# A change to a kernel

A Trainium2 kernel in raw Bass. Each change is traced through the code before it is run; then its result is given, and at the end why.

## The inputs

From the reference program:

~~~python
kernel_name = 'mk_perceiver_d1_seqx_r4_4cc269'
~~~

The reference program's inputs, by name, type and shape:

~~~text
x: float32 [8, 64, 512]
ctx_2048: float32 [8, 1601, 512]
L0_xattn_ln_w: float32 [512]
L0_xattn_ln_b: float32 [512]
L0_xattn_wq: float32 [2048, 512]
L0_xattn_wq_scale: float32 []
L0_xattn_q_in_scale: float32 [512]
L0_xattn_wqx: float32 [2048, 512]
L0_xattn_wqx_scale: float32 []
L0_xattn_qx_in_scale: float32 [512]
L0_xattn_wk: float32 [1024, 512]
L0_xattn_wk_scale: float32 []
L0_xattn_k_in_scale: float32 [512]
L0_xattn_wv: float32 [1024, 512]
L0_xattn_wv_scale: float32 []
L0_xattn_v_in_scale: float32 [512]
L0_xattn_w_kv_x: float32 [2048, 512]
L0_xattn_qln_w: float32 [128]
L0_xattn_qln_b: float32 [128]
L0_xattn_kln_w: float32 [128]
L0_xattn_kln_b: float32 [128]
L0_xattn_qxln_w: float32 [128]
L0_xattn_qxln_b: float32 [128]
L0_xattn_kxln_w: float32 [128]
L0_xattn_kxln_b: float32 [128]
L0_xattn_wproj: float32 [512, 4096]
L0_xattn_proj_w_scale: float32 []
L0_xattn_proj_in_scale: float32 []
L0_xattn_proj_smooth: float32 [4096]
L0_attn_w_qkv: float32 [512, 8192]
L0_attn_w_z: float32 [512, 4096]
L0_attn_w_b: float32 [512, 32]
L0_attn_w_a: float32 [512, 32]
L0_attn_conv_w: float32 [8192, 4]
L0_attn_dt_bias: float32 [32]
L0_attn_a_log: float32 [32]
L0_attn_norm_w: float32 [128]
L0_attn_w_out: float32 [4096, 512]
L0_ffn_gate_w: float32 [8, 512]
L0_ffn_w1: float32 [8, 1024, 512]
L0_ffn_w2: float32 [8, 512, 1024]
L0_ffn_w3: float32 [8, 1024, 512]
~~~

## The kernel

This version passes the check below. Parts that the changes do not touch are left out, as marked.

~~~python
import numpy as np
import concourse.bass as bass
from concourse import mybir
from contextlib import ExitStack
fp32 = mybir.dt.float32
f32r = mybir.dt.float32r
bf16 = mybir.dt.bfloat16
u16 = mybir.dt.uint16
ALU = mybir.AluOpType
ACT = mybir.ActivationFunctionType
AX = mybir.AxisListType
NB, SC, D = 8, 1601, 512
# ... lines 13 to 15 left out
       "smooth": 32, "conv": 64, "norm_w": 320}
NVEC = 321
ROW = {"dt_bias": 0, "a_log": 32, "wq": 64, "wqx": 65, "wk": 66, "wv": 67, "pin": 68, "pw": 69}
# ... lines 19 to 25 stand in the diff
    def __init__(self, sem):
        self.sem, self.n = sem, 0
    def __call__(self, instruction):
# ... lines 29 to 31 left out
class Again:
    def __init__(self, sem, base):
        self.sem, self.base = sem, base
    def at(self, n):
        return self.sem, self.base + n
def program(nc, x_in, vec_in, row_in, const_in, wattn_in, wk_in, wv_in, ctxt_in, ctxr_in, ctxn_in, wproj_in,
            wqkv_in, wz_in, wba_in, wout_in, gate_in, route_in, spare_in, moe_in, out):
    top = ExitStack()
    with top:
        def sem(name):
            return top.enter_context(nc.semaphore(name))
# ... lines 43 to 69 left out
        def bank(i, n=1):
            return ps[:, 512 * i:512 * (i + n)]
        def three(pe, dst, lh, ll, rh, rl, first, last):
            pe.matmul(dst, lh, rh, start=first, stop=False)
            pe.matmul(dst, lh, rl, start=False, stop=False)
            return pe.matmul(dst, ll, rh, start=False, stop=last)
        dv_step, ac_step, pe_step = sem("dv_step"), sem("ac_step"), sem("pe_step")
# ... lines 77 to 83 stand in the diff
        whf = sb12("whf", [128, 4096], f32r)
        wlf = sb12("wlf", [128, 4096], f32r)
        wv, wkh, wkl = (z.rearrange("p (c n) -> p c n", c=4) for z in (wvf[:, :], whf[:, :], wlf[:, :]))
# ... lines 87 to 122 left out
        def s1_sp(sp):
            sp.dma_start(x0[:, :, :], x_in.rearrange("(t p) d -> p t d", p=128)).then_inc(d_x, 16)
            sp.dma_start(vec[:, :], vec_in[:, 0:65]).then_inc(d_vec, 16)
            sp.dma_start(row[:, :], row_in[:, 0:70]).then_inc(d_row, 16)
# ... lines 127 to 138 left out
        def layer_norm_dv(dv, n):
# ... lines 140 to 145 left out
            dv.tensor_scalar(nv[:, :, 0], mv[:, :, 0, 1], 1e-5, None, ALU.add).then_inc(ln_var, 1)
            dv.wait_ge(ln_rs, n + 1)
            for i in range(4):
                dv.tensor_scalar(x0[:, i, :], x0[:, i, :], mv[:, i, 0, 0:1], rs[:, i, 0:1],
                                 ALU.subtract, ALU.mult).then_inc(ln_done, 1)
# ... lines 151 to 156 left out
        def quantize_x_dv(dv, k, part, t):
# ... lines 158 to 166 left out
            dv.tensor_tensor(xq[:, k % 2, :, :], tq1[:, :, :], mb1[:, :, :], ALU.subtract).then_inc(quant_x, 1)
            return t
        def s1_dv(dv):
# ... lines 170 to 176 left out
            for c in range(4):
                dv.wait_ge(x_turned, c + 1)
                dv.tensor_scalar(lnT[:, c, :], bank(c), vec[:, c:c + 1], vec[:, 4 + c:5 + c],
                                 ALU.mult, ALU.add).then_inc(lnT_done, 1)
# ... lines 181 to 186 left out
            for j in range(12):
                s, b0 = j % 2, 4 * (j % 2)
                wsc = row[:, 64 + KIND[j]:65 + KIND[j]]
                if KIND[j] < 3:
# ... lines 191 to 202 left out
                    dv.tensor_scalar(nv1[:, s, :], nv1[:, s, :], 1e-5, None, ALU.add).then_inc(hn_var, 1)
# ... lines 204 to 225 left out
        def split_weight_ac(ac, j):
            s, kind = j % 2, KIND[j]
            ac.wait_ge(d_w[s], 16 * (j // 2 + 1))
            for c in range(4):
                t = cs(ac.activation(wraw[:, s, c, :], wraw[:, s, c, :], ACT.Copy,
                                     scale=vec[:, 8 + 4 * kind + c:9 + 4 * kind + c]))
# ... lines 232 to 234 left out
            ac.activation(wh[:, s, :, :], wraw[:, s, :, :], ACT.Copy).then_inc(w_high, 1)
        def s1_ac(ac):
# ... lines 237 to 243 left out
            for j in range(12):
# ... lines 245 to 247 left out
                if j + 1 >= 10 and j + 1 < 12:
                    g0, b1 = 4 * (j + 1 - 10), 4 * ((j + 1) % 2)
                    for i in range(4):
                        ac.wait_ge(proj, 4 * (j + 1) + i + 1)
                        ac.activation(vv[:, i, g0:g0 + 4, :], bank(b1 + i).rearrange("p (g d) -> p g d", g=4), ACT.Copy,
                                      scale=row[:, 67:68]).then_inc(vv_out, 1)
# ... lines 254 to 281 left out
        def split_weight_po(po, j):
            s = j % 2
            po.wait_ge(w_high, j + 1)
            po.tensor_tensor(wl[:, s, :, :], wraw[:, s, :, :], wh[:, s, :, :].bitcast(fp32),
                             ALU.subtract).then_inc(w_split, 1)
# ... lines 287 to 424 left out
        def self_max_dv(dv, i):
# ... lines 426 to 432 left out
            dv.tensor_tensor(pm[:, s, :, :].rearrange("p (g b) t -> p g b t", g=8), S,
                             am_.unsqueeze(3).to_broadcast([128, 8, 2, 64]), ALU.subtract).then_inc(self_sub, 1)
# ... lines 435 to 443 left out
        def split_ctxt_dv(dv, n):
            w = TILES[n % 13][1]
            dv.wait_ge(ct_high, n + 1)
            dv.tensor_tensor(ctl[:, n % 2, :, 0:w], ctr[:, n % 3, :, 0:w], cth[:, n % 2, :, 0:w].bitcast(fp32),
                             ALU.subtract).then_inc(ct_low, 1)
        def split_ctxt_ac(ac, n):
# ... lines 450 to 453 left out
            ac.activation(cth[:, n % 2, :, 0:w], ctr[:, n % 3, :, 0:w], ACT.Copy).then_inc(ct_high, 1)
        def s1b_dv(dv):
# ... lines 456 to 458 left out
            for i in range(4):
# ... lines 460 to 466 left out
                dv.tensor_tensor(wkl[:, i, :], wv[:, i, :], wkh[:, i, :].bitcast(fp32), ALU.subtract).then_inc(wk_low, 1)
# ... lines 468 to 472 left out
        def self_exp_ac(ac, i):
            ac.wait_ge(self_sub, i + 1)
            ac.activation(pm[:, i % 2, :, :], pm[:, i % 2, :, :], ACT.Exp, scale=SCALE).then_inc(self_exp, 1)
        def s1b_ac(ac):
            self_exp_ac(ac, 0)
            for i in range(4):
# ... lines 479 to 483 left out
                ac.activation(pT[:, :, :].rearrange("p g i -> p (g i)"), bank(4, 2), ACT.Copy).then_inc(self_pT, 1)
# ... lines 485 to 487 left out
                ac.activation(co[:, 0, :], bank(4, 2), ACT.Copy).then_inc(self_co[0], 1)
                if i == 0:
                    ac.wait_ge(d_wv, 16)
                ac.activation(wkh[:, i, :], wv[:, i, :], ACT.Copy).then_inc(wk_high, 1)
# ... lines 492 to 495 left out
        kn_ac, kn_dv, k_turned, k_out = sem("kn_ac"), sem("kn_dv"), sem("k_turned"), sem("k_out")
        scored, neg_max, p_exp, p_turned = sem("scored"), sem("neg_max"), sem("p_exp"), sem("p_turned")
# ... lines 498 to 508 left out
        def qb_load(sp, b):
            if b > 0:
                sp.wait_ge(scored, 16 * b)
# ... lines 512 to 516 left out
        def s3_sp(sp):
# ... lines 518 to 523 left out
            for k in range(4):
                rows = min(512, 128 * NBLK - 512 * k)
                sp.dma_start(xs_d[512 * k:512 * k + rows, 0:512], x_in[0:rows, :]).then_inc(d_x0, 16)
            sp.dma_start(xs_d[:, 512:ROWW], spare_in).then_inc(d_x0, 16)
# ... lines 528 to 581 left out
        def kx_turn_pe(pe, n):
# ... lines 583 to 587 left out
            for p in range(2):
# ... lines 589 to 592 left out
                else:
                    pe.wait_ge(k_out, 2 * (n - 1) + p + 1)
                for g in range(4):
                    f = pe.transpose(bank(4 + p)[:, 128 * g:128 * g + w], src[0:w, 4 * p + g, :], ident[0:w, 0:w])
                f.then_inc(k_turned, 1)
        def score_pe(pe, b, g, w):
# ... lines 599 to 609 left out
            if g == 0:
                pe.wait_ge(k_out, 2 * (13 * b + min(4 * w + 3, 12)) + 2)
            o, width = 512 * w, min(512, SC - 512 * w)
            f = pe.matmul(ps[:, o:o + width], qb[:, g, :], kf[:, g, o:o + width], start=True, stop=True)
            if w >= 2:
                f.then_inc(scored, 1)
        def p_turn_pe(pe, b, g, parts):
            m, s = 8 * b + g, g % 2
            for w in parts:
# ... lines 619 to 624 left out
                else:
                    pe.wait_ge(k_out, 2 * (13 * b + 12) + w + 1)
# ... lines 627 to 697 left out
        def kx_stats_dv(dv, n):
# ... lines 699 to 708 left out
            dv.tensor_scalar(nv[0:w, s, :], mv[0:w, s, :, 1], 1e-5, None, ALU.add).then_inc(kx_var, 1)
        def kn_free(eng, n):
            b, i = divmod(n, 13)
            if i == 0 and b > 0:
                eng.wait_ge(k_turned, 2 * (n - 13) + 2)
            elif i == 1 and b > 0:
                eng.wait_ge(k_turned, 2 * (n - 2) + 2)
                eng.wait_ge(p_turned, 32 * b - 4)
            elif i > 1:
                eng.wait_ge(k_turned, 2 * (n - 1) + 2)
# ... lines 719 to 731 left out
        def split_ctxn_dv(dv, n):
# ... lines 733 to 735 left out
            dv.tensor_tensor(cnl[0:w, i, :], cnr[0:w, n % 2, :], cnh[0:w, i, :].bitcast(fp32),
                             ALU.subtract).then_inc(cn_low, 1)
        def softmax_dv(dv, b, g):
            m, s = 8 * b + g, g % 2
            dv.wait_ge(scored, 2 * m + 2)
# ... lines 741 to 747 left out
        def p_low_dv(dv, b, g, parts):
            m = 8 * b + g
            for w in parts:
# ... lines 751 to 754 left out
                dv.tensor_tensor(ptl[0:n, 4 * w:4 * w + q, :], src, pth[0:n, 4 * w:4 * w + q, :].bitcast(fp32),
                                 ALU.subtract).then_inc(p_low, 1)
        def s3_dv(dv):
# ... lines 758 to 765 left out
            for b in range(NB):
# ... lines 767 to 778 left out
                dv.wait_ge(scored, 16 * b + 1)
                dv.tensor_reduce(mx[:, 0:1], ps[:, 0:1536], AX.X, ALU.max)
                dv.wait_ge(scored, 16 * b + 2)
# ... lines 782 to 807 left out
        def kx_norm_ac(ac, n):
# ... lines 809 to 814 left out
            for g in range(4):
                f = ac.activation(dst[0:w, g, :], src[:, 128 * g:128 * g + 128], ACT.Identity,
                                  scale=rs[0:w, s, g:g + 1], bias=nmr[0:w, s, g:g + 1])
            f.then_inc(kn_ac, 1)
        def k_out_ac(ac, n):
# ... lines 820 to 823 left out
            for p in range(2):
                ac.wait_ge(k_turned, 2 * n + p + 1)
                ac.activation(kf[:, 4 * p:4 * p + 4, o:o + w], bank(4 + p).rearrange("p (g t) -> p g t", g=4)[:, :, 0:w],
                              ACT.Identity, scale=vec[:, 30:31], bias=vec[:, 31:32]).then_inc(k_out, 1)
        def split_ctxn_ac(ac, n):
# ... lines 829 to 833 left out
            ac.activation(cnh[0:w, i, :], cnr[0:w, n % 2, :], ACT.Copy).then_inc(cn_high, 1)
        def p_exp_ac(ac, b, g):
            m, s = 8 * b + g, g % 2
            ac.wait_ge(neg_max, m + 1)
            if g == 0:
                ac.wait_ge(k_turned, 2 * (13 * b + 12) + 2)
# ... lines 840 to 845 left out
        def p_high_ac(ac, b, g, parts):
            m = 8 * b + g
            for w in parts:
# ... lines 849 to 854 left out
                ac.activation(pth[0:n, 4 * w:4 * w + q, :], src, ACT.Copy).then_inc(p_high, 1)
        def pcT_ac(ac, m):
# ... lines 857 to 859 left out
            ac.activation(pcT[:, :, :].rearrange("p c i -> p (c i)"), bank(7), ACT.Copy).then_inc(pcT_out, 1)
        def xo_ac(ac, m):
# ... lines 862 to 865 left out
            ac.activation(xo[:, s, :], bank(7)[:, 0:128], ACT.Copy).then_inc(xo_out, 1)
# ... lines 867 to 946 left out
        def s4_ac(ac):
            for j in range(8):
# ... lines 949 to 957 left out
                ac.activation(pwh[:, j % 2, :, :], pw[:, j % 3, :, :], ACT.Copy).then_inc(pw_high, 1)
        def s4_po(po):
            for j in range(8):
                po.wait_ge(pw_high, j + 1)
                po.tensor_tensor(pwl[:, j % 2, :, :], pw[:, j % 3, :, :], pwh[:, j % 2, :, :].bitcast(fp32),
                                 ALU.subtract).then_inc(pw_split, 1)
# ... lines 964 to 981 left out
        def res_first_dv(dv, i, t):
# ... lines 983 to 987 left out
            dv.tensor_scalar(nv[:, i, 0:1], mv[:, i, 0, 1:2], 1e-5, None, ALU.add).then_inc(res_var, 1)
        def res_second_dv(dv, n, i, xn):
            dv.wait_ge(res_rs, 4 * n + i + 1)
            dv.tensor_scalar(xn[:, i, :], x[:, i, :], mv[:, i, 0, 0:1], rs[:, i, 0:1],
                             ALU.subtract, ALU.mult).then_inc(res_norm, 1)
# ... lines 993 to 1005 left out
        def halves_ac(ac, n, xh):
            for c in range(4):
                ac.wait_ge(res_turned, 4 * n + (4 if c == 0 else c + 1))
                ac.activation(xh[:, c, :], bank(c), ACT.Copy).then_inc(half_high, 1)
        def halves_dv(dv, n, xh, xl):
            for c in range(4):
                dv.wait_ge(half_high, 4 * n + c + 1)
                dv.tensor_tensor(xl[:, c, :], bank(c), xh[:, c, :].bitcast(fp32), ALU.subtract).then_inc(half_low, 1)
        xn4 = ca[:, 2, :, :]
        def s4_dv(dv):
            for j in range(8):
# ... lines 1017 to 1023 left out
                dv.tensor_tensor(cq[:, j % 2, :, :], tq3[:, :, :], mb3[:, :, :], ALU.subtract).then_inc(cat_q, 1)
# ... lines 1025 to 1071 left out
        sq_out, sq_sum, vb_out = sem("sq_out"), sem("sq_sum"), sem("vb_out")
# ... lines 1073 to 1094 left out
        def qkv_split_ac(ac, c):
# ... lines 1096 to 1098 left out
            ac.activation(wqh[:, c % 4, :, :], wr[:, c % 3, :, :], ACT.Copy).then_inc(qkv_high, 1)
        def s5_ac(ac):
            halves_ac(ac, 0, xh)
            ac.wait_ge(d_wba, 16)
            ac.activation(wbah[:, :, :], wba[:, :, :], ACT.Copy).then_inc(wba_high, 1)
            ac.wait_ge(ba_done, 1)
            ac.activation(baT[0:64, :], bank(4)[0:64, :], ACT.Copy).then_inc(baT_out, 1)
            ba = bank(3)[:, 0:256].rearrange("p (i h) -> p i h", i=4)
            ac.wait_ge(ba_turned, 1)
            ac.activation(u0[:, :, :], ba[:, :, 0:32], ACT.Exp, scale=-1.0).then_inc(gate_exp, 1)
# ... lines 1109 to 1116 left out
            for c in range(67):
# ... lines 1118 to 1123 left out
                if c >= 3 and c - 3 < 32:
                    k = c - 3
                    ac.wait_ge(cv_turned, k + 1)
                    if k >= 2:
                        ac.wait_ge(sq_sum, k - 1)
                    ac.activation(sq[:, k % 2, :], bank(6 + k % 2), ACT.Square).then_inc(sq_out, 1)
                if c == 37:
                    ac.wait_ge(sq_sum, 32)
# ... lines 1132 to 1136 left out
                    ac.activation(gT[:, 1, :], bank(5)[:, 128:256], ACT.Copy).then_inc(gT_out, 1)
                if c < 64:
# ... lines 1139 to 1143 left out
                    ac.activation(cv[:, c % 6, :], bank(c % 3), ACT.Copy, scale=cw[:, 4 * c + 3:4 * c + 4]).then_inc(tap0, 1)
        def s5_po(po):
            for c in range(64):
                po.wait_ge(qkv_high, c + 1)
                po.tensor_tensor(wql[:, c % 4, :, :], wr[:, c % 3, :, :], wqh[:, c % 4, :, :].bitcast(fp32),
                                 ALU.subtract).then_inc(qkv_split, 1)
        def s5_pe(pe):
# ... lines 1151 to 1161 left out
            for c in range(67):
                if c >= 3:
# ... lines 1164 to 1170 left out
                    elif k - 2 < 32:
                        pe.wait_ge(sq_out, k - 1)
                    else:
                        pe.wait_ge(vb_out, k - 2 - 32 + 1)
# ... lines 1175 to 1189 left out
        def s5_dv(dv):
            halves_dv(dv, 0, xh, xl)
            dv.wait_ge(wba_high, 1)
            dv.tensor_tensor(wbal[:, :, :], wba[:, :, :], wbah[:, :, :].bitcast(fp32), ALU.subtract).then_inc(wba_low, 1)
# ... lines 1194 to 1198 left out
            dv.tensor_tensor(u1[:, :, :], ba[:, :, 32:64], row[:, 0:32].unsqueeze(1).to_broadcast([128, 4, 32]),
                             ALU.add).then_inc(gate_add, 1)
# ... lines 1201 to 1209 left out
            for c in range(67):
                if c >= 3:
                    k = c - 3
                    w = k % 2
                    if k < 32:
                        dv.wait_ge(sq_out, k + 1)
                        dv.tensor_reduce(ssq[:, k, :], sq[:, w, :].rearrange("p (i d) -> p i d", i=4), AX.X, ALU.add).then_inc(sq_sum, 1)
                    else:
# ... lines 1218 to 1220 left out
                        dv.tensor_tensor(vb[:, :, k - 32, :], bank(6 + w).rearrange("p (i d) -> p i d", i=4),
                                         beta[:, :, k - 32:k - 31].to_broadcast([128, 4, 128]), ALU.mult).then_inc(vb_out, 1)
# ... lines 1223 to 1328 left out
        def s6_sp(sp):
            sp.wait_ge(d_gt, 16)
            sp.wait_ge(vb_out, 32)
# ... lines 1332 to 1360 left out
        def s6_pe(pe):
# ... lines 1362 to 1364 left out
            pe.wait_ge(vb_out, 32)
# ... lines 1366 to 1409 left out
        def s6_po(po):
            for step, i, k in delta_order():
                if step == "build":
# ... lines 1413 to 1415 left out
                    po.tensor_tensor(g, g, negm.unsqueeze(1).to_broadcast([128, 4, 128]), ALU.add).then_inc(g_masked.sem, 1)
                    po.wait_ge(*kqs_out.at(n + 1))
                    po.tensor_tensor(pair(b), pair(b), kq_of(n, 0), ALU.mult).then_inc(b_scaled.sem, 1)
        def s6_ac(ac):
# ... lines 1420 to 1422 left out
            ac.wait_ge(vb_out, 32)
            for step, i, k in delta_order():
# ... lines 1425 to 1450 left out
                elif step == "apply0":
                    for a in range(2):
# ... lines 1453 to 1456 left out
                        ac.activation(wa[:, a, :], bank(4 + 2 * a), ACT.Copy).then_inc(apA_out.sem, 1)
                elif step == "apply1":
                    for a in range(2):
                        ac.wait_ge(*apC.at(8 * i + 2 * k + a + 1))
                        ac.activation(wa[:, a, :], bank(4 + 2 * a), ACT.Copy).then_inc(apC_out.sem, 1)
        def s6_dv(dv):
# ... lines 1463 to 1466 left out
            for step, i, k in delta_order():
# ... lines 1468 to 1500 left out
                elif step == "apply1":
                    for a in range(2):
                        lot = 2 * k + a
                        dv.wait_ge(*apB.at(8 * i + lot + 1))
                        dv.tensor_tensor(wa[:, a, :], bank(5 + 2 * a), vb[:, i, 4 * lot:4 * lot + 4, :].rearrange("p h d -> p (h d)"),
                                         ALU.add).then_inc(apB_out.sem, 1)
# ... lines 1507 to 1530 left out
        d_zr, d_or, z_high = Again(d_co[1], 64), Again(d_qx[0], 64), Again(self_s, 4)
        z_low, o_high, o_low = Again(self_sub, 4), Again(self_exp, 4), Again(self_p, 4)
        sqr_out, sqr_sum, ms_out = Again(self_turned, 4), Again(self_pT, 4), Again(self_o, 8)
        rms_out, gate_done, sz_out = Again(wk_high, 4), Again(wk_low, 4), Again(kx_done, 104)
        og_out, og_turned, ot_high = Again(kx_var, 104), Again(kx_rs, 104), Again(kx_nm, 104)
        ot_low, out_done = Again(kn_ac, 104), Again(kn_dv, 104)
        def z_load(sp, j):
            if j > 0:
                sp.wait_ge(*z_low.at(j))
            sp.dma_start(zr[:, :, :], wz_in[j]).then_inc(d_zr.sem, 16)
            if j > 0:
                sp.wait_ge(*o_low.at(j))
            sp.dma_start(orw[:, :, :], wout_in[4 * j:4 * j + 4].rearrange("c p n -> p c n")).then_inc(d_or.sem, 16)
# ... lines 1544 to 1550 stand in the diff
            ac.wait_ge(*d_zr.at(16 * (j + 1)))
            if j >= 2:
                ac.wait_ge(*gate_done.at(4 * j - 4))
            ac.activation(zh[:, s, :, :], zr[:, :, :], ACT.Copy).then_inc(z_high.sem, 1)
# ... lines 1555 to 1557 left out
            ac.activation(oh[:, s, :, :], orw[:, :, :], ACT.Copy).then_inc(o_high.sem, 1)
        def split_z_dv(dv, j):
            s = j % 2
            dv.wait_ge(*z_high.at(j + 1))
            dv.tensor_tensor(zl[:, s, :, :], zr[:, :, :], zh[:, s, :, :].bitcast(fp32), ALU.subtract).then_inc(z_low.sem, 1)
        def split_o_po(po, j):
            s = j % 2
            po.wait_ge(*o_high.at(j + 1))
            po.tensor_tensor(ol[:, s, :, :], orw[:, :, :], oh[:, s, :, :].bitcast(fp32), ALU.subtract).then_inc(o_low.sem, 1)
# ... lines 1567 to 1571 left out
        def head_mean_dv(dv, n):
# ... lines 1573 to 1576 left out
            dv.tensor_reduce(ms[:, s, :], sqr[:, s, :].rearrange("p (h d) -> p h d", h=4), AX.X, ALU.add).then_inc(sqr_sum.sem, 1)
            dv.wait_ge(*sqr_sum.at(n + 1))
            dv.tensor_scalar(ms[:, s, :], ms[:, s, :], 1.0 / 128.0, 1e-6, ALU.mult, ALU.add).then_inc(ms_out.sem, 1)
# ... lines 1580 to 1615 left out
        def s7_ac(ac):
# ... lines 1617 to 1620 left out
            for n in range(33):
# ... lines 1622 to 1630 left out
                if n >= 1:
# ... lines 1632 to 1635 left out
                    ac.activation(oth[:, k % 2, :], bank(6 + k % 2), ACT.Copy, scale=vec[:, 64:65]).then_inc(ot_high.sem, 1)
# ... lines 1637 to 1645 left out
        def s7_dv(dv):
# ... lines 1647 to 1650 left out
            for n in range(33):
# ... lines 1652 to 1665 left out
                if n >= 1:
                    k = n - 1
                    dv.wait_ge(*ot_high.at(k + 1))
                    dv.scalar_tensor_tensor(otl[:, k % 2, :], bank(6 + k % 2), vec[:, 64:65], oth[:, k % 2, :].bitcast(fp32),
                                            ALU.mult, ALU.subtract).then_inc(ot_low.sem, 1)
            for i in range(4):
                dv.wait_ge(*out_done.at(29 + i))
                t = vs(dv.tensor_tensor(x[:, i, :], bank(i), x[:, i, :], ALU.add))
                res_first_dv(dv, i, t)
                if i == 0:
                    dv.wait_ge(*gate_done.at(32))
# ... lines 1677 to 1683 stand in the diff
        xn = xn8[:, :, 0:512]
        mr = sb8("mr", [128, RAW, 2048])
        mh = sb8("mh", [128, 6, 2048], f32r)
        ml = sb8("ml", [128, 6, 2048], f32r)
        yh, yl = (z[:, 5, :].rearrange("p (c t) -> p c t", c=4) for z in (mh, ml))
        xs = sb8("xs", [128, 2, ROWW])
        xTh = sb8("xTh", [128, 2, 4, 128], f32r)
        xTl = sb8("xTl", [128, 2, 4, 128], f32r)
        sl = sb8("sl", [128, 2, 512])
# ... lines 1693 to 1707 stand in the diff
        sel2 = sb8("sel2", [128, 4, 2, 8])
        nblk = sb8("nblk", [128, 8])
        base = sb8("base", [128, 8])
# ... lines 1711 to 1713 left out
        posi = sb8("posi", [128, 4, 2], mybir.dt.int32)
        cmpj = sb8("cmpj", [128, NBLK, 8])
        ebf = sb8("ebf", [128, NBLK])
        ebi = sb8("ebi", [128, NBLK], mybir.dt.int32)
        wf = sb8("wf", [128, 4, 8])
        wsum = sb8("wsum", [128, 4])
# ... lines 1720 to 1741 stand in the diff
        def chunk_consumed(eng, q):
# ... lines 1743 to 1753 stand in the diff
            if j >= 2:
                sp.wait_ge(*xs_turned.at(j - 1))
                sp.wait_ge(*row_kept.at(j - 1))
            sp.dma_start(xs[:, j % 2, :], xs_d[128 * j:128 * j + 128, :]).then_inc(d_xs[j % 2], 16)
# ... lines 1758 to 1775 stand in the diff
                    chunk_low(sp, q - RAW)
                sp.dma_start(mr[:, q % RAW, :], moe_in[bass.ds(expert[j] * 6 + (3 * (u % 2) + k), 1), :, :].rearrange("a p n -> (a p) n")
# ... lines 1778 to 1786 stand in the diff
                po.wait_ge(d_acc, 16 * j)
            po.indirect_dma_start(out, bass.IndirectOffsetOnAxis(ap=token[:, j:j + 1], axis=0), yo[:, j % 2, :], None,
                                  bounds_check=511, oob_is_err=False, compute_op=ALU.add).then_inc(d_acc, 16)
        def s8_po(po):
            po.wait_ge(*pos_out.at(1))
            po.wait_ge(*tagged.at(2))
            po.wait_ge(res_norm, 8)
            po.wait_ge(d_x0, 80)
            for i in range(4):
# ... lines 1796 to 1807 stand in the diff
            j, s = u // 2, u % 2
            q = SLOT[u, k]
            chunk_low(pe, q)
# ... lines 1811 to 1817 left out
            for c in range(4):
                f = three(pe, bank(2 * s + k), xTh[:, j % 2, c, :], xTl[:, j % 2, c, :],
                          mh[:, q % 6, 512 * c:512 * c + 512], ml[:, q % 6, 512 * c:512 * c + 512], c == 0, c == 3)
# ... lines 1821 to 1828 left out
        def xs_turn_pe(pe, j):
            pe.wait_ge(d_xs[j % 2], 16 * (j // 2 + 1))
# ... lines 1831 to 1835 left out
        def down_pe(pe, u):
# ... lines 1837 to 1840 left out
            if s == 0 and j > 0:
                pe.wait_ge(*y_out.at(j))
# ... lines 1843 to 1845 left out
            f.then_inc(down_done.sem, 1)
        def s8_pe(pe):
# ... lines 1848 to 1857 left out
            pe.wait_ge(d_rt, 16)
            pe.matmul(bank(5)[:, 64:96], rt[:, 0:128], sel[:, :, :].rearrange("p i k -> p (i k)"), start=True, stop=False)
            pe.matmul(bank(5)[:, 64:96], rt[:, 128:256], before[:, :, :].rearrange("p i k -> p (i k)"), start=False, stop=True)
            pe.matmul(bank(5)[:, 96:104], rt[:, 128:256], total[:, :], start=True, stop=True).then_inc(ranked.sem, 1)
# ... lines 1862 to 1873 left out
        def chunk_high_ac(ac, q):
            ac.wait_ge(d_mr[q % RAW], 16 * (q // RAW + 1))
# ... lines 1876 to 1879 left out
            ac.activation(mh[:, q % 6, :], mr[:, q % RAW, :], ACT.Copy).then_inc(mo_high.sem, 1)
# ... lines 1881 to 1885 left out
        def h_high_ac(ac, u):
            ac.wait_ge(*h_turned.at(u + 1))
            if u >= 2:
                ac.wait_ge(*down_done.at(u - 1))
            ac.activation(hh[:, u % 2, :, :].rearrange("p c t -> p (c t)"), bank(4 + u % 2), ACT.Copy).then_inc(h_high.sem, 1)
        def xT_high_ac(ac, j):
            ac.wait_ge(*xs_turned.at(j + 1))
# ... lines 1893 to 1898 stand in the diff
            ac.activation(gwh[:, :, :], gw[:, :, :], ACT.Copy).then_inc(gw_high.sem, 1)
            ac.activation(warm[:, :], gw[:, 0, :], ACT.Exp)
            ac.wait_ge(*lg_done.at(1))
            ac.activation(lgT[0:8, :], bank(4)[0:8, :], ACT.Copy).then_inc(lgT_out.sem, 1)
            ac.wait_ge(*lg_sub.at(1))
            ac.activation(pb[:, :, :], pb[:, :, :], ACT.Exp).then_inc(lg_exp.sem, 1)
            ac.activation(warm[:, :], gw[:, 0, :], ACT.Silu)
# ... lines 1906 to 1915 stand in the diff
                for q in range(3 * u + 2, 3 * u + 5):
# ... lines 1917 to 1925 stand in the diff
                             hh[:, u % 2, :, :].rearrange("p c t -> p (c t)").bitcast(fp32), ALU.subtract).then_inc(h_low.sem, 1)
        def h_mul_dv(dv, u):
            dv.wait_ge(*h_silu.at(u + 1))
            dv.wait_ge(*up3_done.at(u + 1))
            dv.tensor_tensor(sl[:, u % 2, :], bank(2 * (u % 2) + 1), sl[:, u % 2, :], ALU.mult).then_inc(h_mul.sem, 1)
        def xT_low_dv(dv, j):
# ... lines 1932 to 1949 stand in the diff
            dv.wait_ge(*gw_high.at(1))
            dv.tensor_tensor(gwl[:, :, :], gw[:, :, :], gwh[:, :, :].bitcast(fp32), ALU.subtract).then_inc(gw_low.sem, 1)
            lg = bank(5)[:, 0:32].rearrange("p (i k) -> p i k", i=4)
            dv.wait_ge(*lg_turned.at(1))
            t = vs(dv.tensor_reduce(m8[:, :], lg, AX.X, ALU.max))
            dv.wait_ge(dv_step, t)
            dv.tensor_tensor(pb[:, :, :], lg, over8(m8[:, :]), ALU.subtract).then_inc(lg_sub.sem, 1)
            dv.wait_ge(*lg_exp.at(1))
            t = vs(dv.tensor_reduce(wsum[:, :], pb[:, :, :], AX.X, ALU.add))
# ... lines 1959 to 1963 left out
            dv.wait_ge(d_later, 16)
# ... lines 1965 to 1979 left out
            for i in range(4):
                dv.wait_ge(dv_step, t_none if i == 0 else t)
                nxt = before[:, i + 1, :] if i < 3 else total[:, :]
                f = dv.tensor_tensor(nxt, before[:, i, :], sel[:, i, :], ALU.add)
# ... lines 1984 to 1986 left out
            for k in range(2):
                vs(dv.tensor_scalar(sel2[:, :, k, :], cnt[:, :, :], float(k), None, ALU.is_equal))
            t = vs(dv.tensor_tensor(wf[:, :, :], pb[:, :, :], sel[:, :, :], ALU.mult))
            dv.wait_ge(dv_step, t)
            t = vs(dv.tensor_reduce(wsum[:, :], wf[:, :, :], AX.X, ALU.add))
# ... lines 1992 to 1998 stand in the diff
            rank = bank(5)[:, 64:96].rearrange("p (i k) -> p i k", i=4)
            t = vs(dv.tensor_tensor(cmp0[:, 0, :, 0:4], bank(5)[:, 96:104].unsqueeze(2).to_broadcast([128, 8, 4]),
                                    rt[:, 256:260].unsqueeze(1).to_broadcast([128, 8, 4]), ALU.is_gt))
            dv.wait_ge(dv_step, t)
            t = vs(dv.tensor_reduce(nblk[:, :], cmp0[:, 0, :, 0:4], AX.X, ALU.add))
            dv.wait_ge(dv_step, t)
            t = vs(dv.tensor_tensor(cmp1[:, 0, :, :], nblk[:, :].unsqueeze(1).to_broadcast([128, 8, 8]), later[:, :, :], ALU.mult))
            dv.wait_ge(dv_step, t)
            t = vs(dv.tensor_reduce(base[:, :], cmp1[:, 0, :, :], AX.X, ALU.add))
            dv.wait_ge(dv_step, t)
            t = vs(dv.scalar_tensor_tensor(slot[:, :, :], base[:, :].unsqueeze(1).to_broadcast([128, 4, 8]), 128.0, rank,
                                           ALU.mult, ALU.add))
            t_end = vs(dv.tensor_tensor(nblk[:, :], base[:, :], nblk[:, :], ALU.add))
            dv.wait_ge(dv_step, t)
            t = vs(dv.tensor_tensor(pick[:, :, :, :], slot[:, :, :].unsqueeze(2).to_broadcast([128, 4, 2, 8]),
                                    sel2[:, :, :, :], ALU.mult))
            dv.wait_ge(dv_step, t)
            t = vs(dv.tensor_reduce(posf[:, :, :], pick[:, :, :, :], AX.X, ALU.add))
# ... lines 2017 to 2019 left out
            t = vs(dv.tensor_tensor(cmpj[:, :, :], nblk[:, :].unsqueeze(1).to_broadcast([128, NBLK, 8]),
                                    rt[:, 272:272 + NBLK].unsqueeze(2).to_broadcast([128, NBLK, 8]), ALU.is_le))
            dv.wait_ge(dv_step, t)
# ... lines 2023 to 2052 stand in the diff
            s1_sp(sp)
            s1b_sp(sp)
            s3_sp(sp)
# ... lines 2056 to 2105 left out
def layout(inputs):
    a = {k: np.asarray(v) for k, v in inputs.items()}
    X = {k[9:]: v for k, v in a.items() if k.startswith("L0_xattn_")}
# ... lines 2109 to 2117 left out
    row = np.concatenate([A["dt_bias"], A["a_log"]] + [X[k].reshape(1) for k in (
        "wq_scale", "wqx_scale", "wk_scale", "wv_scale", "proj_in_scale", "proj_w_scale")] +
        [np.tril(np.ones((8, 8), np.float32), -1).reshape(64)])
    row = np.broadcast_to(row, (128, NROW))
    k, i = np.arange(128)[:, None], np.arange(128)[None, :]
    upper = (k // 64 == i // 64) & (k <= i)
    const = np.stack([np.eye(128), upper, np.where(upper, 0.0, NEG)], axis=1).astype(np.float32)
    wattn = np.concatenate([X["wq"], X["wqx"], X["wk"], X["wv"]]).reshape(12, 512, 4, 128).transpose(0, 3, 2, 1)
    kvt = X["w_kv_x"].T.reshape(4, 128, 2, 1024).transpose(2, 1, 0, 3)
# ... lines 2127 to 2129 left out
    up = [M[n].reshape(8, 2, 512, 4, 128).transpose(0, 1, 4, 3, 2) for n in ("w1", "w3")]
    down = M["w2"].reshape(8, 512, 2, 4, 128).transpose(0, 2, 4, 3, 1)
    route = np.concatenate([(k < i), np.ones((128, 128)), np.tile(128.0 * np.arange(4), (128, 1)),
# ... lines 2133 to 2139 stand in the diff
        "wproj": X["wproj"].T.reshape(32, 128, 512),
        "wqkv": A["w_qkv"].reshape(4, 128, 64, 128).transpose(2, 1, 0, 3),
        "wz": A["w_z"].reshape(4, 128, 8, 512).transpose(2, 1, 0, 3),
        "wba": np.concatenate([A["w_b"], A["w_a"]], axis=1).reshape(4, 128, 64).transpose(1, 0, 2),
# ... lines 2144 to 2146 left out
        "moe": np.stack(up + [down], axis=2).reshape(48, 128, 2048),
# ... lines 2148 to 2162 left out
~~~

## The check

Each version is built for the chip and then run in the instruction-level simulator with its race detector on. The run must end, and the outputs must be finite and agree with the reference within bounds. A version can fail by a data race, a semaphore race, a deadlock, NaN or inf, wrong values, a read of memory that it has not written, or a refusal by the build. The simulator fills memory that was never written with NaN and refuses most reads of bytes that still belong to an earlier tile. The race detector takes semaphore waits and drains, with what follows from them, as order. Queue order serves between TensorE's matmuls and transposes, except in the row-tile case below; on another engine it does not order a compute instruction's write after an earlier compute instruction's read, whatever the distance. It also counts as data races, when nothing orders them, two engines on one PSUM bank and 32-partition quadrant, reads included; two matmuls from different row tiles of one tiling mode into one bank and quadrant; and two Pool instructions in which different Q7 cores both read or both write the same 16 partitions, the cores being counted from each operand's start partition. A wait on an engine's compute instruction covers its earlier compute instructions. Most reads of SBUF or PSUM bytes last written under another tensor's name are refused, padding included.

## Change 1, to the kernel above

~~~diff
--- before.py
+++ after.py
@@ -19,7 +19,7 @@
 NROW = 134
 KIND = (0, 0, 0, 0, 1, 1, 1, 1, 2, 2, 3, 3)
 NBLK = 15
-ROWW = 521
+ROWW = 528
 TILES = [(128 * i, 128) for i in range(12)] + [(1536, 65)]
 SCALE = 1.0 / float(np.sqrt(128.0))
 class Steps:
@@ -77,7 +77,7 @@
         vs, cs, ts = Steps(dv_step), Steps(ac_step), Steps(pe_step)
         d_x, d_vec, d_row, d_cst = sem("d_x"), sem("d_vec"), sem("d_row"), sem("d_cst")
         consts_set = sem("consts_set")
-        d_x0 = sem("d_x0")
+        d_x0, d_gw, d_later, d_rt = sem("d_x0"), sem("d_gw"), sem("d_later"), sem("d_rt")
         s12 = ExitStack()
         sb12 = stack_sb(s12)
         wvf = sb12("wvf", [128, 4096])
@@ -1544,7 +1544,11 @@
         def s7_sp(sp):
             sp.wait_ge(*apD_out.at(32))
             sp.wait_ge(*d_xt.at(256))
-            for j in range(8):
+            z_load(sp, 0)
+            sp.dma_start(gw[:, :, :], gate_in).then_inc(d_gw, 16)
+            sp.dma_start(later[:, :, :], row_in[:, 70:134].rearrange("p (j k) -> p j k", j=8)).then_inc(d_later, 16)
+            sp.dma_start(rt[:, :], route_in).then_inc(d_rt, 16)
+            for j in range(1, 8):
                 z_load(sp, j)
         def split_z_ac(ac, j):
             s = j % 2
@@ -1677,7 +1681,7 @@
                 else:
                     res_second_dv(dv, 1, i - 1, xn)
             res_second_dv(dv, 1, 3, xn)
-        RAW = 5
+        RAW = 6
         s8 = ExitStack()
         sb8 = stack_sb(s8)
         xn8 = sb8("xn8", [128, 4, ROWW])
@@ -1693,15 +1697,12 @@
         hh = sb8("hh", [128, 2, 4, 128], f32r)
         hl = sb8("hl", [128, 2, 4, 128], f32r)
         yo = sb8("yo", [128, 2, 512])
-        rt = sb8("rt", [128, 272 + NBLK])
-        gw = sb8("gw", [128, 4, 8])
         lgT = sb8("lgT", [128, 512])
         gwh = sb8("gwh", [128, 4, 8], f32r)
         gwl = sb8("gwl", [128, 4, 8], f32r)
         pb = sb8("pb", [128, 4, 8])
         m8 = sb8("m8", [128, 4])
         cnt = sb8("cnt", [128, 4, 8])
-        later = sb8("later", [128, 8, 8])
         cmp0 = sb8("cmp0", [128, 4, 8, 8])
         cmp1 = sb8("cmp1", [128, 4, 8, 8])
         sel = sb8("sel", [128, 4, 8])
@@ -1720,22 +1721,25 @@
         before = sb8("before", [128, 4, 8])
         total = sb8("total", [128, 8])
         mine8 = sb8("mine8", [128, NBLK, 8])
-        wmul = sb8("wmul", [128, 2, 8])
+        wmul = sb8("wmul", [128, NBLK, 8])
         wrow = sb8("wrow", [128, NBLK])
         token = sb8("token", [128, NBLK], mybir.dt.int32)
         warm = sb8("warm", [128, 8])
+        rt = sb8("rt", [128, 272 + NBLK])
+        gw = sb8("gw", [128, 4, 8])
+        later = sb8("later", [128, 8, 8])
         s8.close()
-        d_gw, d_later, d_rt, d_out = sem("d_gw"), sem("d_later"), sem("d_rt"), sem("d_out")
+        d_out = sem("d_out")
         d_mr, d_xs, d_sorted, d_acc = sems("d_mr", RAW), sems("d_xs", 2), sem("d_sorted"), sem("d_acc")
         gw_high, gw_low, lg_done = Again(pc_turned, 64), Again(pcT_out, 64), Again(xo_done, 64)
         lgT_out, lg_turned, lg_sub, lg_exp = Again(xo_out, 64), Again(cat_y, 8), Again(cat_q, 8), Again(pw_high, 8)
         sel_out, ranked, pos_out, eb_out = Again(pw_split, 8), Again(attn_out, 4), Again(pw_used, 7), Again(wba_high, 1)
-        mo_high, up_low, down_low = Again(k_turned, 208), Again(k_out, 208), Again(scored, 128)
+        mo_high, mo_low, mine_out = Again(k_turned, 208), Again(k_out, 208), Again(scored, 128)
         up1_done, up3_done, down_done = Again(neg_max, 64), Again(p_exp, 64), Again(qkv_done, 64)
         h_silu, h_mul, h_turned = Again(p_turned, 256), Again(p_high, 256), Again(p_low, 256)
         h_high, h_low, y_out = Again(pv_done, 64), Again(pc_out, 64), Again(qkv_split, 64)
         xs_turned, xT_high, xT_low, row_kept = Again(tap0, 64), Again(conv_out, 64), Again(silu_out, 64), Again(cv_turned, 64)
-        tagged = Again(sq_out, 32)
+        tagged, token_kept, wrow_out = Again(sq_out, 32), Again(sq_sum, 32), Again(vb_out, 32)
         NU = 2 * NBLK
         CHUNKS = [c for u in range(NU + 2) for c in ((u, 0), (u, 1), (u - 2, 2)) if 0 <= c[0] < NU]
         SLOT = {c: q for q, c in enumerate(CHUNKS)}
@@ -1743,11 +1747,7 @@
             u, k = CHUNKS[q]
             eng.wait_ge(*(up1_done, up3_done, down_done)[k].at(u + 1))
         def chunk_low(eng, q):
-            u, k = CHUNKS[q]
-            if k == 2:
-                eng.wait_ge(*down_low.at(u + 1))
-            else:
-                eng.wait_ge(*up_low.at(2 * u + k + 1))
+            eng.wait_ge(*mo_low.at(q + 1))
         def xs_load(sp, j):
             if j == 0:
                 sp.wait_ge(d_sorted, 128)
@@ -1758,18 +1758,17 @@
         def s8_sp(sp):
             sp.wait_ge(res_turned, 8)
             sp.dma_start(out.rearrange("(t p) d -> p t d", p=128), x[:, :, :]).then_inc(d_out, 16)
-            sp.dma_start(gw[:, :, :], gate_in).then_inc(d_gw, 16)
-            sp.dma_start(later[:, :, :], row_in[:, 70:134].rearrange("p (j k) -> p j k", j=8)).then_inc(d_later, 16)
-            sp.dma_start(rt[:, :], route_in).then_inc(d_rt, 16)
             sp.wait_ge(*eb_out.at(1))
             expert = {}
             for q, (u, k) in enumerate(CHUNKS):
                 j = u // 2
                 if j not in expert:
                     expert[j] = sp.value_load(ebi[0:1, j:j + 1], min_val=0, max_val=7)
+                if q == 2:
+                    xs_load(sp, 0)
+                    xs_load(sp, 1)
                 if q == RAW:
-                    for j0 in range(3):
-                        xs_load(sp, j0)
+                    xs_load(sp, 2)
                 if k == 0 and u % 2 == 0 and u >= 4 and u // 2 + 1 < NBLK:
                     xs_load(sp, u // 2 + 1)
                 if q >= RAW:
@@ -1778,9 +1777,13 @@
                              ).then_inc(d_mr[q % RAW], 16)
             sp.wait_ge(d_out, 16)
             sp.wait_ge(d_acc, 16 * NBLK)
+        def row_keep_po(po, j):
+            po.wait_ge(d_xs[j % 2], 16 * (j // 2 + 1))
+            po.tensor_copy(token[:, j:j + 1], xs[:, j % 2, 520:521].bitcast(mybir.dt.int32)).then_inc(token_kept.sem, 1)
+            po.tensor_tensor(wmul[:, j, :], xs[:, j % 2, 512:520], mine8[:, j, :], ALU.mult).then_inc(row_kept.sem, 1)
         def row_add(po, j):
             po.wait_ge(*y_out.at(j + 1))
-            po.wait_ge(*row_kept.at(j + 1))
+            po.wait_ge(*token_kept.at(j + 1))
             if j == 0:
                 po.wait_ge(d_out, 16)
             else:
@@ -1796,12 +1799,11 @@
                 for k in range(2):
                     po.indirect_dma_start(xs_d[:, :], bass.IndirectOffsetOnAxis(ap=posi[:, i, k:k + 1], axis=0),
                                           xn8[:, i, :], None).then_inc(d_sorted, 16)
-            for u in range(NU):
-                q = SLOT[u, 2]
-                po.wait_ge(*mo_high.at(q + 1))
-                po.tensor_tensor(ml[:, q % 6, :], mr[:, q % RAW, :], mh[:, q % 6, :].bitcast(fp32), ALU.subtract).then_inc(down_low.sem, 1)
-                if u % 2 == 1 and u >= 5:
-                    row_add(po, (u - 5) // 2)
+            po.wait_ge(*mine_out.at(1))
+            for j in range(NBLK):
+                row_keep_po(po, j)
+                if j >= 2:
+                    row_add(po, j - 2)
             for j in range(NBLK - 2, NBLK):
                 row_add(po, j)
         def up_pe(pe, u, k):
@@ -1893,6 +1895,12 @@
             if j >= 2:
                 ac.wait_ge(*up3_done.at(2 * j - 2))
             ac.activation(xTh[:, j % 2, :, :].rearrange("p c t -> p (c t)"), bank(7), ACT.Copy).then_inc(xT_high.sem, 1)
+        def y_out_ac(ac, j):
+            ac.wait_ge(*wrow_out.at(j + 1))
+            ac.wait_ge(*down_done.at(2 * j + 2))
+            if j >= 2:
+                ac.wait_ge(d_acc, 16 * (j - 1))
+            ac.activation(yo[:, j % 2, :], bank(6), ACT.Copy, scale=wrow[:, j:j + 1]).then_inc(y_out.sem, 1)
         def s8_ac(ac):
             halves_ac(ac, 1, yh)
             ac.wait_ge(d_gw, 16)
@@ -1906,10 +1914,12 @@
             for q in range(2):
                 chunk_high_ac(ac, q)
             xT_high_ac(ac, 0)
-            for u in range(NU + 1):
+            for u in range(NU + 3):
+                if u % 2 == 0 and u >= 4:
+                    y_out_ac(ac, u // 2 - 2)
                 if u < NU:
                     h_silu_ac(ac, u)
-                if u >= 1:
+                if 1 <= u <= NU:
                     h_high_ac(ac, u - 1)
                 if u % 2 == 0 and u // 2 + 1 < NBLK:
                     xT_high_ac(ac, u // 2 + 1)
@@ -1917,9 +1927,9 @@
                     if q < 3 * NU:
                         chunk_high_ac(ac, q)
         def chunk_low_dv(dv, q):
-            if q >= 0 and q < 3 * NU and CHUNKS[q][1] < 2:
+            if q < 3 * NU:
                 dv.wait_ge(*mo_high.at(q + 1))
-                dv.tensor_tensor(ml[:, q % 6, :], mr[:, q % RAW, :], mh[:, q % 6, :].bitcast(fp32), ALU.subtract).then_inc(up_low.sem, 1)
+                dv.tensor_tensor(ml[:, q % 6, :], mr[:, q % RAW, :], mh[:, q % 6, :].bitcast(fp32), ALU.subtract).then_inc(mo_low.sem, 1)
         def h_low_dv(dv, u):
             dv.wait_ge(*h_high.at(u + 1))
             dv.tensor_tensor(hl[:, u % 2, :, :].rearrange("p c t -> p (c t)"), bank(4 + u % 2),
@@ -1932,18 +1942,6 @@
             dv.wait_ge(*xT_high.at(j + 1))
             dv.tensor_tensor(xTl[:, j % 2, :, :].rearrange("p c t -> p (c t)"), bank(7),
                              xTh[:, j % 2, :, :].rearrange("p c t -> p (c t)").bitcast(fp32), ALU.subtract).then_inc(xT_low.sem, 1)
-        def row_keep_dv(dv, j):
-            dv.wait_ge(d_xs[j % 2], 16 * (j // 2 + 1))
-            vs(dv.tensor_copy(token[:, j:j + 1], xs[:, j % 2, 520:521].bitcast(mybir.dt.int32)))
-            t = vs(dv.tensor_tensor(wmul[:, j % 2, :], xs[:, j % 2, 512:520], mine8[:, j, :], ALU.mult))
-            dv.wait_ge(dv_step, t)
-            dv.tensor_reduce(wrow[:, j:j + 1], wmul[:, j % 2, :], AX.X, ALU.add).then_inc(row_kept.sem, 1)
-        def y_out_dv(dv, j):
-            dv.wait_ge(*row_kept.at(j + 1))
-            dv.wait_ge(*down_done.at(2 * j + 2))
-            if j >= 2:
-                dv.wait_ge(d_acc, 16 * (j - 1))
-            dv.tensor_scalar(yo[:, j % 2, :], bank(6), wrow[:, j:j + 1], None, ALU.mult).then_inc(y_out.sem, 1)
         def over8(a):
             return a.unsqueeze(2).to_broadcast([128, 4, 8])
         def route_dv(dv):
@@ -1992,7 +1990,7 @@
             dv.wait_ge(dv_step, t)
             t = vs(dv.reciprocal(wsum[:, :], wsum[:, :]))
             dv.wait_ge(d_rt, 16)
-            dv.tensor_copy(xn8[:, :, 520].bitcast(mybir.dt.int32), rt[:, 260:264]).then_inc(tagged.sem, 1)
+            dv.tensor_copy(xn8[:, :, 520:528].bitcast(mybir.dt.int32), rt[:, 260:264].unsqueeze(2).to_broadcast([128, 4, 8])).then_inc(tagged.sem, 1)
             dv.wait_ge(dv_step, t)
             dv.tensor_tensor(xn8[:, :, 512:520], wf[:, :, :], over8(wsum[:, :]), ALU.mult).then_inc(tagged.sem, 1)
             dv.wait_ge(*ranked.at(1))
@@ -2023,30 +2021,29 @@
             t = vs(dv.tensor_reduce(ebf[:, :], cmpj[:, :, :], AX.X, ALU.add))
             dv.wait_ge(dv_step, t)
             dv.tensor_scalar(ebi[:, :], ebf[:, :], 7.0, None, ALU.min).then_inc(eb_out.sem, 1)
-            return vs(dv.tensor_tensor(mine8[:, :, :], ebf[:, :].unsqueeze(2).to_broadcast([128, NBLK, 8]),
-                                       rt[:, 264:272].unsqueeze(1).to_broadcast([128, NBLK, 8]), ALU.is_equal))
+            dv.tensor_tensor(mine8[:, :, :], ebf[:, :].unsqueeze(2).to_broadcast([128, NBLK, 8]),
+                             rt[:, 264:272].unsqueeze(1).to_broadcast([128, NBLK, 8]), ALU.is_equal).then_inc(mine_out.sem, 1)
+        def row_weight_dv(dv, j):
+            dv.wait_ge(*row_kept.at(j + 1))
+            dv.tensor_reduce(wrow[:, j:j + 1], wmul[:, j, :], AX.X, ALU.add).then_inc(wrow_out.sem, 1)
         def s8_dv(dv):
             halves_dv(dv, 1, yh, yl)
-            t_mine = route_dv(dv)
+            route_dv(dv)
             for q in range(2):
                 chunk_low_dv(dv, q)
-            dv.wait_ge(dv_step, t_mine)
             xT_low_dv(dv, 0)
-            row_keep_dv(dv, 0)
             for u in range(NU + 2):
-                if u % 2 == 0 and u >= 4:
-                    y_out_dv(dv, u // 2 - 2)
                 if 1 <= u <= NU:
                     h_low_dv(dv, u - 1)
                 if u % 2 == 0 and u // 2 + 1 < NBLK:
                     xT_low_dv(dv, u // 2 + 1)
-                    row_keep_dv(dv, u // 2 + 1)
+                if u % 2 == 1 and u < NU:
+                    row_weight_dv(dv, u // 2)
                 chunk_low_dv(dv, 3 * u + 2)
                 if u < NU:
                     h_mul_dv(dv, u)
                 chunk_low_dv(dv, 3 * u + 3)
                 chunk_low_dv(dv, 3 * u + 4)
-            y_out_dv(dv, NBLK - 1)
         block = top.enter_context(nc.Block())
         @block.sync
         def _(sp):
@@ -2133,7 +2130,7 @@
                             np.arange(512).reshape(4, 128).T, np.tile(np.arange(8), (128, 1)),
                             np.tile(np.arange(NBLK), (128, 1))], axis=1).astype(np.float32)
     spare = np.concatenate([np.zeros((128 * NBLK, 8), np.float32),
-                            np.full((128 * NBLK, 1), 1 << 20, np.int32).view(np.float32)], axis=1)
+                            np.full((128 * NBLK, 8), 1 << 20, np.int32).view(np.float32)], axis=1)
     return {
         "x": a["x"].reshape(512, 512), "vec": vec, "row": row, "const": const, "wattn": wattn,
         "wk": kvt[0], "wv": kvt[1], "ctxt": ctxt, "ctxr": ctxr, "ctxn": ctx,
~~~

### Trace

1. The hunks in order:
- `ROWW` goes from 521 to 528, which widens `xn8`, `xs` and the rows of `xs_d`.
- `d_gw`, `d_later` and `d_rt` are created early. `s7_sp` loads `gw`, `later` and `rt` after `z_load(sp, 0)`.
- `RAW` goes from 5 to 6 (`mr`, `d_mr`). The three loaded tensors move to the end of the s8 stack. `wmul` gets NBLK slots.
- `mo_low` uses `k_out`, `mine_out` uses `scored`, `token_kept` uses `sq_sum`, `wrow_out` uses `vb_out`.
- `chunk_low` becomes one counter. `xs_load` 0 and 1 move to q=2, and `xs_load` 2 to q=6.
- Pool takes `row_keep_po` and loses the down-chunk subtraction. ScalarE takes `y_out_ac`. VectorE takes every chunk low and `row_weight_dv`.
- The tag columns become 520:528, and `spare` becomes 16 columns wide.

2. Row width. `sp.dma_start(xs_d[:, 512:ROWW], spare_in)` now needs 16 columns, and `spare` is 8 zeros plus 8 tags, which is 16. `xn8` columns 0:512 come from the norm and 512:520 from the weight multiply. Columns 520:528 come from `rt[:, 260:264].unsqueeze(2).to_broadcast([128, 4, 8])`, whose shape [128,4,8] equals the output's. Every byte of a scattered row is written, and `tagged.at(2)` covers both writes. `d_x0` still reaches 4·16+16 = 80. The declarations of `xs_d` and `spare_in` are left out.

3. Early loads. Are `gw`, `later` and `rt` over bytes still used by s7? They now follow 3·49152 bytes of `mr`, `mh` and `ml` plus more than 40 KiB of other tensors, so they begin about 190 KB into the s8 stack. The s6 users are ordered by `sp.wait_ge(*apD_out.at(32))` before the DMAs. The s7 allocations are left out. Among the printed s7 tensors, `zr`, `orw` and double-buffered `zh`, `zl`, `oh`, `ol` are 8 and 16 KiB each, about 80 KiB. Nothing printed places a live buffer that high. Readers wait on `d_gw`, `d_later` and `d_rt`, each with one DMA of 16.

4. Space. `mr`, `mh` and `ml` take 147456 bytes, `xn8` 8448, `xs` 4224. The six 4096-byte tensors take 24576 and `lgT` 2048, giving 186752. The routing tensors add about 7000, giving about 193.8 KB. The Trainium skill's SBUF page leaves about 208 KiB, or 212992 bytes, so about 19 KB remains for the outer tensors. Those include `x` at 8192 bytes, `vec`, `row` and constants. The full list is left out, so the total cannot be completed; the printed part fits.

5. Semaphore bases. `k_out` counts 2·104 = 208. `scored` increments for w=2,3 over 64 heads, 128. `sq_sum` gets 32 and `vb_out` gets 32 from k=32..63. All bases agree. Can a new increment meet an old wait? The old `sq_sum` and `vb_out` waits end in s5 and s6, while Pool first increments after `mine_out`, behind all the routing. Each new phase has one incrementing engine: Pool for `token_kept` and `row_kept`, VectorE for `wrow_out`, ScalarE for `y_out`.

6. Chunk order. The list starts (0,0),(0,1),(1,0),(1,1),(2,0),(2,1),(0,2). VectorE does 0 and 1, then 3u+2, 3u+3, 3u+4: u=0 gives 2,3,4, and u=29 gives 89 with 90 and 91 guarded. All 90 are subtracted in order, so `mo_low.at(q + 1)` names chunk q. Chunk 6 reloads `mr` slot 0 after `mo_low.at(1)`, and that subtraction itself waited on `mo_high.at(1)`, so both readers are done. The slots of `mr` and `mh` are now both q%6.

7. `ml` reuse. The subtraction for q=6 waits only on `mo_high.at(7)`. PE must have finished chunk 0 first. That relies on the `chunk_consumed` wait in `chunk_high_ac`, in lines left out; the up chunks on VectorE already depend on that chain, and the down chunks now use the same helper with the same slot. Nothing printed weakens it.

8. Pool rows. j=0 waits `d_xs[0]` at 16, copies the token as int32 to int32, then multiplies `xs` by `mine8` after `mine_out`. Both operands are in SBUF, legal for Pool, and all operands start at partition 0 so each Q7 core keeps its own partitions. The second instruction does not read the first's output. The indirect DMA waits on `token_kept.at(j + 1)`. `xs_load` 2 waits on `xs_turned.at(1)` and `row_kept.at(1)`; the later Pool instruction covers the token copy, so overwriting `xs` slot 0 is ordered, as is its next semaphore increment.

9. Weights. `row_weight_dv` waits on `row_kept.at(j + 1)` before reducing `wmul[:, j, :]`. ScalarE waits on `wrow_out.at(j + 1)` before using `wrow` as scale. Each j has its own slot, so no overwrite exists. Removing `t_mine` loses no order, since VectorE no longer reads `mine8`; its read of `ebf` follows the earlier `dv_step` wait.

10. Output. `y_out_ac` reads PSUM bank 6 after `down_done.at(2 * j + 2)`, and PE waits on `y_out.at(j)` before the next pair. At j=2 ScalarE waits for `d_acc` 16, so row_add 0 has read `yo` slot 0. `row_add` 1 itself waited for 16 before issue, so partial increments of two DMAs cannot mix. ScalarE does y_out j at u=2j+4; j=14 lands at u=32, the last value of `range(NU + 3)`. The `u <= NU` bound keeps `h_high_ac` at 29.

11. Is there a cycle? At u=4 ScalarE waits for down of unit 1. Its chunk is q=9, made high at ScalarE u=2 and low at VectorE u=2. `h_low` of unit 1 is also at VectorE u=2. `wrow_out.at(1)` comes at VectorE u=1. PE's outer order is left out, but the chunk list puts down 1 beside up 3, whose chunks are 7 and 8, finished by u=2. Down 2, beside up 4, then needs y_out 0, issued first at ScalarE u=4.

12. Loader against Pool. `xs_load` 5 stands at q=22 and waits for keep 3, which follows add 0, which needs ScalarE u=4 and chunks up to 9. Those are loaded. In general load j needs add j-5, from ScalarE u=2j-6, with chunks near 6j-18 against a loader at 6j-8. At the tail, keep 14 follows add 11, y_out 11 is at u=26, and row_weight 14 is at VectorE u=29. At q=2 the loader waits for `d_sorted` 128, which needs only routing and Pool's scatters. No loop closes.

13. Weighing. The riskiest new access is the early DMA into `gw`, `later` and `rt`. Its order rests on `apD_out.at(32)` and on the high placement, with the s7 layout and the full space sum unseen. The ring, the Pool handover and the ScalarE output all have closing waits. The forecast is a pass, with remaining doubt about space and overlap.

Verdict before the run: it passes the check (chance of passing: 77 in 100).

### Result

The version passed the check. It also gave the right result on a Trainium2 chip.

## Why change 1 passed

A near version read memory that it had not written, or went out of bounds:

~~~text
RuntimeError: Attempt to read data for sbuf tensor xn8 (id: 110) accessed memory that's potentially conflicting with
  - xh (line 46, 
~~~

From that version to this one:

~~~diff
--- before.py
+++ after.py
@@ -1991,5 +1991,5 @@
             t = vs(dv.reciprocal(wsum[:, :], wsum[:, :]))
             dv.wait_ge(d_rt, 16)
-            dv.tensor_copy(xn8[:, :, 520].bitcast(mybir.dt.int32), rt[:, 260:264]).then_inc(tagged.sem, 1)
+            dv.tensor_copy(xn8[:, :, 520:528].bitcast(mybir.dt.int32), rt[:, 260:264].unsqueeze(2).to_broadcast([128, 4, 8])).then_inc(tagged.sem, 1)
             dv.wait_ge(dv_step, t)
             dv.tensor_tensor(xn8[:, :, 512:520], wf[:, :, :], over8(wsum[:, :]), ALU.mult).then_inc(tagged.sem, 1)
~~~

The most breakable place is the row widening. `ROWW = 528` makes each of the four `xn8` rows 528 words wide, and the scatter reads whole rows through `xn8[:, i, :]`.

The norm writes 0:512 and the weights write 512:520. The last eight words are written only by the copy into `xn8[:, :, 520:528]` from `rt[:, 260:264].unsqueeze(2).to_broadcast([128, 4, 8])`. Both writes increment `tagged`, and Pool waits `tagged.at(2)` before scattering.

The near version kept the write to column 520 alone. That was complete when `ROWW` was 521; at 528 it leaves 521:528, seven words or 28 bytes per row, without a write under the name `xn8`. The message names a read of `xn8` whose bytes may still belong to `xh`. Likely the reader is the scatter; the printed message does not name the instruction. The deciding rule comes from the check: most reads of SBUF or PSUM bytes last written under another tensor's name are refused, padding included.

On the DRAM side `spare` grows to 8 + 8 = 16 columns, matching `xs_d[:, 512:ROWW]`. The rest of the change holds too: `row_kept` guards the reload of `xs`, `d_acc` guards `yo`, and `mo_low` counts the chunks in list order.

The trace in hindsight. The forecast was right. Step 2 decided it: it covered all 528 columns and tied both writes to `tagged.at(2)`.

Step 12 is false at "needs ScalarE u=4 and chunks up to 9": ScalarE runs in order, and its u=3 trip makes chunks 11, 12 and 13 high before `y_out_ac` at u=4, so chunks up to 13 are needed. The loader stands at q=22, so no cycle arises.

Steps 3, 4, 7 and 11 rested partly on left-out lines: s7 placement, the outer tensors, `chunk_consumed` waits and PE's outer order. The pass settles these for the simulator, and the chip gave the right result.

To carry over. When a change widens a row that a later DMA moves whole, check that every added column, padding included, is written under that tensor's name before the DMA reads it, and that the DRAM filler grows by the same width.
